# A change to a kernel

A Trainium2 kernel in raw Bass. Each change is traced through the code before it is run; then its result is given, and at the end why.

## The inputs

From the reference program:

~~~python
kernel_name = 'mk_sandwich_d2_jaxref_r8_529ce3'
~~~

The reference program's inputs, by name, type and shape:

~~~text
L0_attn_x: float32 [2, 1024, 128]
L0_attn_w_rms_mix: float32 [128]
L0_attn_w_rms_ffn: float32 [128]
L0_attn_Wg: float32 [128, 128]
L0_attn_bg: float32 [128]
L0_attn_Wv: float32 [128, 128]
L0_attn_bv: float32 [128]
L0_attn_Wd: float32 [128, 128]
L0_attn_bd: float32 [128]
L0_attn_W_gate: float32 [128, 384]
L0_attn_W_up: float32 [128, 384]
L0_attn_W_out: float32 [384, 128]
L0_ffn_Wqkv: float32 [6, 128, 3072]
L0_ffn_q_scale: float32 [6, 64]
L0_ffn_k_scale: float32 [6, 64]
L0_ffn_Wo: float32 [6, 1024, 128]
L0_ffn_ln_g: float32 [6, 128]
L0_ffn_ln_b: float32 [6, 128]
L0_ffn_W1: float32 [6, 128, 682]
L0_ffn_b1: float32 [6, 682]
L0_ffn_W2: float32 [6, 341, 128]
L0_ffn_b2: float32 [6, 128]
L1_attn_W_qkv: float32 [384, 128]
L1_attn_W_out: float32 [128, 128]
L1_ffn_gate_w: float32 [128, 8]
L1_ffn_Wg: float32 [8, 128, 256]
L1_ffn_Wu: float32 [8, 128, 256]
L1_ffn_Wd: float32 [8, 256, 128]
~~~

## The kernel

This version passes the check below. Parts that the changes do not touch are left out, as marked.

~~~python
import concourse.bass as bass
import numpy as np
from concourse import mybir
from contextlib import ExitStack
F32 = mybir.dt.float32
BF16 = mybir.dt.bfloat16
ALU = mybir.AluOpType
ACT = mybir.ActivationFunctionType
AX = mybir.AxisListType
P = 128
B, S, D = 2, 1024, 128
NT = S // P
HALF = 512
NH = S // HALF
DEPTH, HEADS, DH, WIN = 6, 16, 64, 32
PAIRS = HEADS // 2
CH = 4
CB = NT // CH
KW = WIN + P
FA = 384
FI = 341
FJ = [128, 128, FI - 256]
NE, EI, TOPK = 8, 256, 128
LH, LC = 16, 8
NEG = -2.0 ** 100
STAGES = "ABCD"
LAYERS = 6
class Flow:
    def __init__(self, ctx, nc, name):
        self.sem = ctx.enter_context(nc.semaphore(name))
        self.used = 0
    def take(self, n=1):
        self.used += n
        return self.used
    def peek(self, n):
        return self.used + n
    def settle(self, eng):
        if self.used:
            eng.sem_inc(self.sem, -self.used)
        self.used = 0
def mixed_layers_kernel(nc, a, out, stages):
    ctx = ExitStack()
    with ctx:
        def sb(name, shape, dt=F32):
            return ctx.enter_context(nc.sbuf_tensor(name, shape, dt))
        def flow(name):
            return Flow(ctx, nc, name)
        X = sb("X", [P, B * NT, D])
        XT = sb("XT", [P, B, S])
        XN = sb("XN", [P, S])
        YT = sb("YT", [P, S])
        NTOK = sb("NTOK", [P, NT, D])
        XS = sb("XS", [P, S])
        XS1 = sb("XS1", [P, S])
        ident = sb("ident", [P, P])
        identb = sb("identb", [P, P], BF16)
        bandmask = sb("bandmask", [P, 2, 2, 2 * WIN], BF16)
        minus_half = sb("minus_half", [P, 8])
        eps_tile = sb("eps_tile", [P, 4])
        NTOK1 = sb("NTOK1", [P, NT, D])
        bn, bn1 = sb("bn", [P, NT, 6]), sb("bn1", [P, NT, 6])
        mv, mv1 = sb("mv", [P, NT, 2]), sb("mv1", [P, NT, 2])
        ms, ms1 = sb("ms", [P, NT]), sb("ms1", [P, NT])
        ve, ve1 = sb("ve", [P, NT]), sb("ve1", [P, NT])
        rstd, rstd1 = sb("rstd", [P, NT]), sb("rstd1", [P, NT])
        nmr = sb("nmr", [P, NT])
        NTOKk, bnk, mvk = (NTOK, NTOK1), (bn, bn1), (mv, mv1)
        msk, vek, rstdk = (ms, ms1), (ve, ve1), (rstd, rstd1)
        WQ = sb("WQ", [P, PAIRS * 384])
        WO = sb("WO", [P, PAIRS, D])
        W1 = sb("W1", [P, 2 * FI])
        W2 = sb("W2", [P, 3, D])
        PL = sb("PL", [P, 9])
        QKS = sb("QKS", [P, 2, 256])
        COS0 = sb("COS0", [P, NT, 256])
        SIN0 = sb("SIN0", [P, NT, 256])
        COSL = sb("COSL", [P, NT, 256])
        SINL = sb("SINL", [P, NT, 256])
        COSL1 = sb("COSL1", [P, NT, 256])
        SINL1 = sb("SINL1", [P, NT, 256])
        QKT = sb("QKT", [P, 2, WIN + S])
# ... lines 82 to 88 stand in the diff
        R2 = sb("R2", [P, CB, 256])
        R2B = sb("R2B", [P, CB, 256])
        RR = sb("RR", [P, CB, 256])
        QK = sb("QK", [P, 2, CB, 2, P])
        NMX = sb("NMX", [P, 4])
        PB = sb("PB", [P, 2, 4, 2 * WIN])
        PSUMS = sb("PSUMS", [P, 2, 4])
        RO = sb("RO", [P, 2, 4])
        RKB = sb("RKB", [32 + B * NE, HALF], BF16)
        BIG = sb("BIG", [P, PAIRS * S])
        OTS = BIG[:, :].rearrange("p (h s) -> p h s", h=PAIRS)
        PS = ctx.enter_context(nc.psum_tensor("PS", [P, 8, HALF], F32))
        x_loaded, mask_loaded, stage_a_loaded, tables_loaded, wq_loaded, s_out = (
            ctx.enter_context(nc.semaphore(n)) for n in
            ("x_loaded", "mask_loaded", "stage_a_loaded", "tables_loaded", "wqkv_loaded", "out_written"))
        def bank_tiles(bank, t):
            return PS[:, bank + t // 4, (t % 4) * P:(t % 4 + 1) * P]
        made = flow("constants_made")
        W3 = BIG[:, 0:3 * D].rearrange("p (k n) -> p k n", k=3)
        WGA = BIG[:, 384:384 + FA]
        WUA = BIG[:, 768:768 + FA]
        WOA = BIG[:, 1152:1152 + FA].rearrange("p (j n) -> p j n", j=3)
        PA = BIG[:, 1536:1541]
        bandmask_f32 = BIG[:, 7168:7168 + 3 * KW].rearrange("p (m k) -> p m k", m=3)
        with nc.Block() as block:
            @block.sync
            def _(sp):
                sp.dma_start(X[:, :, :], a["x"].rearrange("(t p) d -> p t d", p=P)).then_inc(x_loaded, 16)
                sp.dma_start(bandmask_f32, a["bandmask"]).then_inc(mask_loaded, 16)
                for dst, name in ((W3, "w3"), (WGA, "wga"), (WUA, "wua"), (WOA, "woa"), (PA, "pa")):
                    sp.dma_start(dst, a[name]).then_inc(stage_a_loaded, 16)
                sp.dma_start(COS0[:, :, :], a["cos"]).then_inc(tables_loaded, 16)
                sp.dma_start(SIN0[:, :, :], a["sin"]).then_inc(tables_loaded, 16)
                scales = a["qks"][0:1, :, :].partition_broadcast(P)
                sp.dma_start(QKS[:, :, :], scales.rearrange("p o k n -> p (o k) n")).then_inc(tables_loaded, 16)
                sp.dma_start(WQ[:, :], a["wqkv"][0, :, :]).then_inc(wq_loaded, 16)
                sp.wait_ge(x_loaded, 16)
                sp.wait_ge(mask_loaded, 16)
                sp.wait_ge(stage_a_loaded, 5 * 16)
            @block.scalar
            def _(act):
                act.wait_ge(mask_loaded, 16)
                for g in range(4):
                    rows, keys = slice(WIN * g, WIN * g + WIN), slice(WIN * g, WIN * g + 2 * WIN)
                    tiles = bandmask[rows, :, :, :].rearrange("p v t k -> p (v t) k")
                    nc.scalar.activation(tiles[:, 0, :], bandmask_f32[rows, 0, keys], ACT.Copy)
                    nc.scalar.activation(tiles[:, 1:4, :], bandmask_f32[rows, 1, keys].unsqueeze(1)
                                         .to_broadcast([WIN, 3, 2 * WIN]), ACT.Copy)
            @block.gpsimd
            def _(pool):
                pool.memset(ident[:, :], 0.0).then_inc(made.sem, 1)
                pool.memset(identb[:, :], 0.0).then_inc(made.sem, 1)
                pool.memset(minus_half[:, :], -0.5)
                pool.memset(VS[0:WIN, 0, 0, :], 0.0)
                pool.memset(QKT[:, 1, 0:WIN], 0.0)
                pool.wait_ge(made.sem, made.take(2))
                for m in (ident, identb):
                    pool.affine_select(out=m[:, :], in_=m[:, :], compare_op=ALU.not_equal, fill=1.0,
                                       base=0, pattern=[[-1, P]], channel_multiplier=1)
                made.settle(pool)
        to_tokens = flow("tile_transposed_to_tokens")
        stats_in = flow("bn_stats_done")
        aggr_in = flow("mean_var_done")
        var_in = flow("variance_ready")
        rstd_in = flow("rstd_ready")
        ntok_in = flow("normalised_tile_ready")
        nfeat_in = flow("normalised_half_in_psum")
        res_in = flow("normalised_tile_for_residual")
        rstd_first = flow("rstd_of_first_part_ready")
        shift_first = flow("shift_of_first_part_ready")
        ntok_first = flow("normalised_tile_of_first_part_ready")
        class Part:
            def __init__(self, tokens=None, features=None, dst=None, scale=1.0, residual=None):
                self.tokens, self.features, self.dst = tokens, features, dst
                self.scale, self.residual = scale, residual
            def source(self, k, t):
                return self.tokens(t) if self.tokens is not None else bank_tiles(4 * k, t)
        def norm(*parts, rms=False, eps=1e-5):
            split = len(parts) > 1
            with nc.Block() as block:
# ... lines 169 to 190 left out
                def _(dve):
                    def statistics(k, part, tiles):
# ... lines 193 to 202 left out
                        if rms:
# ... lines 204 to 206 left out
                            nc.vector.scalar_tensor_tensor(ve[:, cols], ms[:, cols], eps, mv[:, cols, 1],
                                                           ALU.add, ALU.add).then_inc(var_in.sem, 1)
                        else:
                            nc.vector.tensor_scalar(ve[:, cols], mv[:, cols, 1], eps, None, ALU.add)\
# ... lines 211 to 234 left out
                    for k, part in enumerate(parts):
                        if part.residual is not None:
                            ready = ntok_first if split and k == 0 else res_in
                            dve.wait_ge(ready.sem, ready.take(NT))
                            nc.vector.tensor_tensor(part.residual, part.residual, NTOKk[k][:, :, :], ALU.add)
# ... lines 240 to 246 left out
                def _(pool):
                    for k in range(len(parts)):
                        done = rstd_first if split and k == 0 else rstd_in
                        for h in range(NH):
                            cols = slice(4 * h, 4 * h + 4)
                            pool.wait_ge(var_in.sem, var_in.take())
                            nc.gpsimd.tensor_tensor(rstdk[k][:, cols], vek[k][:, cols], minus_half[:, 0:4],
# ... lines 254 to 278 left out
        def x_tiles(b):
            return lambda t: X[:, bass.ds(b * NT + t, 1), :].rearrange("p o d -> p (o d)")
        def x_batch(b):
            return X[:, bass.ds(b * NT, NT), :]
# ... lines 283 to 285 left out
        if "A" in stages:
# ... lines 287 to 293 left out
            SGA = SQ[:, :, :, :].rearrange("p k a b -> p k (a b)")
# ... lines 295 to 304 left out
            with nc.Block() as block:
# ... lines 306 to 323 left out
                def _(dve):
                    def operands(b, h):
# ... lines 326 to 330 left out
                        nc.vector.tensor_scalar(SCA[b][:, cols], SCA[b][:, cols], 0.998, 0.001,
                                                ALU.mult, ALU.add).then_inc(scan_in.sem, 1)
                    def scan(b):
                        dve.wait_ge(scan_in.sem, scan_in.take(4))
                        nc.vector.tensor_tensor_scan(YTa[b], SCA[b], SCX[b], 0.0, ALU.mult, ALU.add)\
                            .then_inc(scan_in.sem, 1)
                    def residual(b):
                        dve.wait_ge(scan_in.sem, scan_in.take())
                        nc.vector.tensor_tensor(X1[b], YTa[b], XSa[b][:, :], ALU.add)
# ... lines 340 to 355 left out
            with nc.Block() as block:
# ... lines 357 to 391 left out
                def _(dve):
# ... lines 393 to 401 left out
                    def output(n):
                        b, cols = n // 2, slice(n % 2 * HALF, (n % 2 + 1) * HALF)
                        dve.wait_ge(ffn_in.sem, ffn_in.take())
                        nc.vector.tensor_tensor(YTa[b][:, cols], PS[:, 4 + n, :], X1[b][:, cols], ALU.add)
# ... lines 406 to 417 left out
        if "B" in stages:
# ... lines 419 to 422 left out
            SINs = [t[:, :, :].rearrange("p t (g v d) -> p t g v d", v=2, d=DH // 2) for t in SINk]
            R2s = [t[:, :, :].rearrange("p j (g v d) -> p j g v d", v=2, d=DH // 2) for t in R2k]
            RRg = RR[:, :, :].rearrange("p j (g d) -> p (j g) d", d=DH)
            QKg = [QK[:, k, :, :, :].rearrange("p j k (h d) -> p (j k h) d", d=DH) for k in range(2)]
# ... lines 427 to 429 left out
            PQ, TQ, SC, PX, PO = PS[:, 0:2, :], PS[:, 2, :], PS[:, 3:5, :], PS[:, 5, :], PS[:, 6:8, :]
# ... lines 431 to 442 left out
            sq_in = flow("squares_ready")
# ... lines 444 to 504 left out
            with nc.Block() as block:
# ... lines 506 to 564 left out
                def _(pe):
                    def project_qk(m):
# ... lines 567 to 575 left out
                        for j in range(CB):
                            t0 = (CB * c + j) * P
                            mm = nc.tensor.matmul(PQ[:, m % 2, j * 256:(j + 1) * 256],
# ... lines 579 to 646 left out
                    def step(g):
# ... lines 648 to 687 left out
                            for h in range(2):
                                nc.tensor.matmul(
                                    SC[:, h, 0:P], identb[:, :],
                                    bandmask[:, 0 if c == 0 else 1, :, :].rearrange("p t k -> p (t k)"),
                                    start=True, stop=False)
                        if there(g):
                            c = g % CH
                            pe.wait_ge(qkt_in.sem, qkt_in.take())
                            for t in range(2):
                                for w in range(4):
                                    for h in range(2):
                                        rows = slice(DH * h, DH * h + DH)
                                        t0 = window_start(c, w, t)
                                        mm = nc.tensor.matmul(
                                            SC[WIN * w:WIN * w + WIN, h, DH * t:DH * t + DH],
                                            QKT[rows, 0, WIN + t0:2 * WIN + t0],
                                            QKT[rows, 1, t0:t0 + 2 * WIN],
                                            start=False, stop=t == 1)
                            mm.then_inc(sc_in.sem, 1)
                        if there(g - 3):
                            c = (g - 3) % CH
                            if g - 3 > 0:
                                pe.wait_ge(o_free.sem, o_free.take())
                            for w in range(4):
                                for t in range(2):
                                    for h in range(2):
                                        keys = slice(2 * WIN * t, 2 * WIN * t + 2 * WIN)
                                        vals = VX if w % 2 else VS
                                        cols = 256 + P * h + WIN * w
                                        mm = nc.tensor.matmul(
                                            PO[DH * h:DH * h + DH, t, WIN * w:WIN * w + WIN],
                                            vals[keys, c, w // 2, DH * h:DH * h + DH],
                                            XB[keys, (g - 1) % CH, cols:cols + WIN],
                                            start=True, stop=True)
                            mm.then_inc(o_ps.sem, 1)
                        if ffn:
                            feed_forward(*ffn, g)
                    def settle():
                        for f in (*vs_dma, qk_in, pn_in, sc_free, qkt_in, xs_dma, wq_in, vp_in, o_free,
                                  layer_pe, shift_in, ntok_in, xn_in, gelu_free, xo_in):
                            f.settle(pe)
                    for g in range(-3, TOTAL + 4):
                        step(g)
                    pe.wait_ge(sc_free.sem, sc_free.take())
                    pe.wait_ge(o_free.sem, o_free.take())
                    pe.wait_ge(xo_in.sem, xo_in.take(NH))
                    settle()
                @block.scalar
                def _(act):
                    def feed_forward(l, b, g):
                        def shift(h):
                            act.wait_ge(x_in.sem, x_in.take())
                            first = 1 if h == 0 else 0
                            nc.scalar.activation(
                                YT[D // 2:P, h * HALF + first:(h + 1) * HALF],
                                XT[D // 2:P, b, h * HALF - 1 + first:(h + 1) * HALF - 1],
                                ACT.Copy).then_inc(shift_in.sem, 1)
                        def affine(h):
                            act.wait_ge(nfeat_in.sem, nfeat_in.take())
                            nc.scalar.activation(XN[:, h * HALF:(h + 1) * HALF], PS[:, FEAT[h], :],
                                                 ACT.Identity, scale=PL[:, 0:1], bias=PL[:, 1:2])\
                                .then_inc(xn_in.sem, 1)
                        def gelu(i):
                            w, j = FJ[i % 3], i % 3
                            act.wait_ge(gate_in.sem, gate_in.take())
                            nc.scalar.activation(GL[i % 2][0:w, :], GU[i % 2][0][0:w, :], ACT.Gelu,
                                                 bias=PL[0:w, 5 + j:6 + j]).then_inc(gelu_in.sem, 1)
                        if b == 0:
                            act.wait_ge(layer_act.sem, layer_act.take())
                        nc.scalar.activation(eps_tile[0:1, 0:1], minus_half[0:1, 0:1], ACT.Gelu)
                        shift(0)
                        affine(0)
                        shift(1)
                        if there(g + 4):
                            squares(g + 4)
                        gelu(0)
                        gelu(1)
                        affine(1)
                        for i in range(2, 6):
                            gelu(i)
# ... lines 768 to 775 stand in the diff
                        nc.scalar.activation(
                            OTS[:, pair, c * CB * P:(c + 1) * CB * P]
                            .rearrange("p (j t q) -> p t j q", j=CB, t=2),
                            PO[:, :, 0:P].rearrange("p t (j q) -> p t j q", j=CB), ACT.Copy)\
                            .then_inc(o_free.sem, 1)
                    def step(g):
                        values, probs = there(g), there(g - 2)
                        if there(g):
                            c = g % CH
                            act.wait_ge(qkt_ps.sem, qkt_ps.take())
                            nc.scalar.activation(
                                QKT[:, :, WIN + c * CB * P:WIN + (c + 1) * CB * P],
                                TQ.rearrange("p (k s) -> p k s", k=2), ACT.Copy).then_inc(qkt_in.sem, 1)
                        if there(g - 4) and not feed_forward_at(g - 1):
                            outputs(g - 4)
                        if values or probs:
                            cols = slice(0 if values else 256, 512 if probs else 256)
                            act.wait_ge(vp_ps.sem, vp_ps.take())
                            nc.scalar.activation(XB[:, g % CH, cols], PX[:, cols], ACT.Copy)\
                                .then_inc(vp_in.sem, 1)
                        if there(g + 3) and not feed_forward_at(g - 1):
                            squares(g + 3)
                        if there(g):
                            act.wait_ge(nmx_in.sem, nmx_in.take())
                            for h in range(2):
                                for t in range(2):
                                    u = 2 * h + t
                                    ex = nc.scalar.activation(PB[:, g % 2, u, :],
                                                              SC[:, h, DH * t:DH * t + DH], ACT.Exp,
                                                              bias=NMX[:, u:u + 1],
                                                              accum_out=PSUMS[:, g % 2, u:u + 1])
                            ex.then_inc(sc_free.sem, 1)
                        if feed_forward_at(g):
                            outputs(g - 3)
                            feed_forward(*feed_forward_at(g), g)
                    for g in range(-3, TOTAL + 4):
                        step(g)
                    for f in (proj_in, qkt_ps, vp_ps, o_ps, nmx_in, layer_act, x_in, nfeat_in, gate_in):
                        f.settle(act)
                @block.vector
                def _(dve):
                    def feed_forward(l, b):
                        def residual(h):
                            dve.wait_ge(wo_in.sem, wo_in.take())
                            cols = slice(h * HALF, (h + 1) * HALF)
                            nc.vector.tensor_tensor(XT[:, b, cols], XT[:, b, cols], PS[:, WOUT[h], :], ALU.add)\
                                .then_inc(x_in_dve.sem, 1)
                            dve.wait_ge(x_in_dve.sem, x_in_dve.take())
                            dve.sem_inc(x_in.sem, 1)
                            nc.vector.tensor_copy(YT[0:D // 2, cols], XT[0:D // 2, b, cols])\
                                .then_inc(shift_in.sem, 1)
                        def statistics(h):
                            dve.wait_ge(to_tokens.sem, to_tokens.take())
                            for t, tile in tokens_of(h):
                                nc.vector.bn_stats(bn[:, t, :], tile).then_inc(stats_in.sem, 1)
                            for t, tile in tokens_of(h):
                                dve.wait_ge(stats_in.sem, stats_in.take())
                                nc.vector.bn_aggr(mv[:, t, :], bn[:, t, :]).then_inc(aggr_in.sem, 1)
                            dve.wait_ge(aggr_in.sem, aggr_in.take(4))
                            nc.vector.tensor_scalar(ve[:, 4 * h:4 * h + 4], mv[:, 4 * h:4 * h + 4, 1],
                                                    1e-5, None, ALU.add).then_inc(var_in.sem, 1)
                        def normalise(h):
                            dve.wait_ge(rstd_in.sem, rstd_in.take())
                            for t, tile in tokens_of(h):
                                nc.vector.tensor_scalar(NTOK[:, t, :], tile, mv[:, t, 0:1],
                                                        rstd[:, t:t + 1], ALU.subtract, ALU.mult)\
                                    .then_inc(ntok_in.sem, 1)
                        def gated(i):
                            h, j, w = i // 3, i % 3, FJ[i % 3]
                            dve.wait_ge(gelu_in.sem, gelu_in.take())
                            dve.wait_ge(up_in.sem, up_in.take())
                            nc.vector.scalar_tensor_tensor(
                                HB[0:w, j, h * HALF:(h + 1) * HALF], GU[i % 2][1][0:w, :],
                                PL[0:w, 2 + j:3 + j], GL[i % 2][0:w, :], ALU.add, ALU.mult)\
                                .then_inc(gelu_free.sem, 1)
                        def add_out(h):
                            dve.wait_ge(wo_in.sem, wo_in.take())
                            cols = slice(h * HALF, (h + 1) * HALF)
                            nc.vector.scalar_tensor_tensor(XT[:, b, cols], PS[:, DOWN[h], :], PL[:, 8:9],
                                                           XT[:, b, cols], ALU.add, ALU.add)\
                                .then_inc(xo_in.sem, 1)
                        if b == 0:
                            dve.wait_ge(layer_dve.sem, layer_dve.take())
                        residual(0)
                        statistics(0)
                        normalise(0)
                        residual(1)
                        statistics(1)
                        gated(0)
                        normalise(1)
                        for i in range(1, 4):
                            gated(i)
                        add_out(0)
                        gated(4)
                        gated(5)
                        add_out(1)
                    def step(g):
                        if there(g + 2):
                            l, b, pair, c = where(g + 2)
                            t = slice(CB * c, CB * c + CB)
                            qk = PQ[:, g % 2, :].rearrange("p (j n) -> p j n", j=CB)
                            qk5 = qk.rearrange("p j (g v d) -> p j g v d", v=2, d=DH // 2)
                            if (g + 2) % (B * SLOT) == 0:
                                if l > 0:
                                    dve.wait_ge(table_in.sem, table_in.take(2))
                                if 0 < l < LAYERS - 1:
# ... lines 882 to 888 stand in the diff
                            dve.wait_ge(sc_free.sem, g)
                            nc.vector.reciprocal(RO[:, k, :], PSUMS[:, k, :]).then_inc(ro_in.sem, 1)
                        if there(g + 2):
                            nc.vector.tensor_tensor(
                                R2s[g % 2].rearrange("p j g v d -> p (j g) v d"),
                                qk5[:, :, :, ::-1, :].rearrange("p j g v d -> p (j g) v d"),
                                SINs[l % 2][:, t, :, :, :].rearrange("p j g v d -> p (j g) v d"), ALU.mult)\
                                .then_inc(rot_in.sem, 1)
                        if there(g - 1):
                            dve.wait_ge(ro_in.sem, ro_in.take())
                            nc.vector.tensor_tensor(
                                PB[:, k, :, :], PB[:, k, :, :],
                                RO[:, k, :].unsqueeze(2).to_broadcast([P, 4, 2 * WIN]), ALU.mult)\
                                .then_inc(pn_in.sem, 1)
                        def maxima():
                            dve.wait_ge(sc_in.sem, sc_in.take())
                            nc.vector.tensor_reduce(
                                NMX[:, :].rearrange("p (h t) -> p h t", h=2),
                                SC[:, :, 0:P].rearrange("p h (t k) -> p h t k", t=2),
                                AX.X, ALU.max, negate=True).then_inc(nmx_in.sem, 1)
                        tail = feed_forward_at(g - 1)
                        if there(g) and not tail:
                            maxima()
                        if there(g + 1):
                            dve.wait_ge(rr_in.sem, rr_in.take())
                            nc.vector.scalar_tensor_tensor(QKg[(g + 1) % 2], RN[:, (g + 1) % 2, :].unsqueeze(2)
                                                           .to_broadcast([P, 8, DH]), 1e12, RRg,
                                                           ALU.min, ALU.mult)\
                                .then_inc(qk_in.sem, 1)
                        if tail:
                            feed_forward(*tail)
                            if there(g):
                                maxima()
                    for g in range(-3, TOTAL + 4):
                        step(g)
                    for f in (rr_in, table_in, sq_in, sc_in, ro_in, layer_dve, wo_in, x_in_dve, to_tokens,
                              stats_in, aggr_in, rstd_in, gelu_in, up_in):
                        f.settle(dve)
                @block.gpsimd
                def _(pool):
                    def feed_forward(l, b):
                        def inverse_deviation(h):
                            pool.wait_ge(var_in.sem, var_in.take())
                            nc.gpsimd.tensor_tensor(rstd[:, 4 * h:4 * h + 4], ve[:, 4 * h:4 * h + 4],
                                                    minus_half[:, 0:4], ALU.pow).then_inc(rstd_in.sem, 1)
                        tables = b == 0 and l + 1 < LAYERS
                        if tables:
                            pool.wait_ge(qks_in.sem, qks_in.take())
                            make_table(nc.gpsimd, l + 1, 0)
                        for h in range(NH):
                            inverse_deviation(h)
                        if tables:
                            make_table(nc.gpsimd, l + 1, 1)
                    def step(g):
                        if there(g + 1):
                            pool.wait_ge(rot_in.sem, rot_in.take())
                            if g + 1 > 0:
                                pool.wait_ge(qk_in.sem, g + 1)
                            nc.gpsimd.tensor_tensor(RR[:, :, :], R1k[(g + 1) % 2][:, :, :], R2k[(g + 1) % 2][:, :, :],
                                                    ALU.add)\
# ... lines 949 to 955 stand in the diff
                    for g in range(-3, TOTAL + 4):
                        step(g)
                    for f in (rot_in, n2_in, var_in, qks_in):
                        f.settle(pool)
            norm(*[Part(features=XT[:, b, :], residual=x_batch(b)) for b in range(B)])
        if "C" in stages:
            WC = BIG[:, 0:384]
            WOC = BIG[:, 384:512]
            HM = BIG[:, 512:516]
            BDM = BIG[:, 640:768]
            CAU = BIG[:, 768:896]
            QM = BIG[:, 3200:3200 + S].rearrange("p (t j s) -> p t j s", j=4, s=P)
            AM = [r[:, :, :].rearrange("p a b -> p (a b)").rearrange("p (g n) -> p g n", g=4)
                  for r in (COS0, XT)]
            ONES = SIN0[:, 4:8, :].rearrange("p a b -> p (a b)")
            CMASK = SQ[:, 0, :, :].rearrange("p g d -> p (g d)").rearrange("p (j n) -> p j n", n=P)
            VM = [r[:, :, :].rearrange("p a b -> p (a b)").rearrange("p (j n) -> p j n", n=P)
                  for r in (R1, R2)]
            layer_c = flow("stage_c_weights_in")
            qv_ps = flow("qv_tile_in_psum")
            qv_in = flow("qv_tile_copied")
            qv_free = flow("qv_bank_copied")
            k_ps = flow("k_in_psum")
            kmx_in = flow("k_max_ready")
            ke_in = flow("k_exp_ready")
            ke_pe = flow("k_exp_ready_for_transposes")
            z_in = flow("k_cumulated")
            qs_in = flow("q_softmax_step")
            qe_in = flow("q_shifted")
            qx_in = flow("q_exp_ready")
            qn_in = flow("q_normalised")
            qt_ps = flow("q_transposed")
            ket_in = flow("k_token_major_ready")
            qp_in = flow("q_scaled_ready")
            kt_ps = flow("k_transposed")
            qm_in = flow("q_by_head_ready")
            qm_used = flow("q_by_head_used")
            a_ps = flow("scores_in_psum")
            a_in = flow("scores_masked")
            st_ps = flow("state_update_in_psum")
            bdt_in = flow("state_update_masked")
            bd_in = flow("state_ready")
            oc_ps = flow("linear_out_in_psum")
            vm_in = flow("values_masked")
            vm_used = flow("masked_values_used")
            oct_in = flow("linear_out_feature_major")
            yc_ps = flow("projection_in_psum")
            with nc.Block() as block:
                @block.sync
                def _(sp):
                    for dst, n in ((WC, "wc"), (WOC, "woc"), (HM, "headmask"), (BDM, "blockdiag"),
                                   (CAU, "causal"), (CMASK, "colmask")):
                        sp.dma_start(dst, a[n]).then_inc(layer_c.sem, 16)
                    sp.wait_ge(layer_c.sem, layer_c.take(96))
                    layer_c.settle(sp)
                @block.vector
                def _(dve):
                    nc.vector.memset(ONES, 1.0)
            SINGLE = "p a b -> p (a b)"
            KEk = [r[:, 0:4, :].rearrange(SINGLE) for r in (COSL, COSL1)]
            ZRk = [r[:, 4:8, :].rearrange(SINGLE) for r in (COSL, COSL1)]
            KETk = [r[:, 0:4, :].rearrange("p a (c n) -> p (a c) n", n=P) for r in (SINL, SINL1)]
            QPk = [r[:, 4:8, :].rearrange(SINGLE) for r in (SINL, SINL1)]
            QVk = [BIG[:, o:o + NT * 256].rearrange("p (t n) -> p t n", n=256) for o in (1152, 4224)]
            SQ8k = [q[:, :, 0:P].rearrange("p t (h c) -> p t h c", c=LC) for q in QVk]
            BDk = [[BIG[:, o:o + P] for o in offsets] for offsets in ((896, 7296), (7424, 7552))]
            BDTk = [BIG[:, o:o + P] for o in (1024, 7680)]
            XBC = XB[:, :, :].rearrange("p c n -> p (c n)")
            XNk, ZEk, YTk = (XN[:, :], XBC[:, 0:S]), (XS, XS1), (YT[:, :], XS[:, :])
            OCTk = [SIN0[:, 0:4, :].rearrange(SINGLE), XN[:, :]]
            qk3 = [(r[:, 0, 0:P], r[:, 0, P:2 * P], r[:, 1, 0:P]) for r in (RR, R1B)]
            norm(*[Part(tokens=x_tiles(b), dst=XNk[b]) for b in range(B)])
            with nc.Block() as block:
                @block.tensor
                def _(pe):
                    def keys(b):
                        for h in range(NH):
                            mm = nc.tensor.matmul(PS[:, h, :], WC[:, 256:384], XNk[b][:, h * HALF:(h + 1) * HALF],
                                                  start=True, stop=True)
                        mm.then_inc(k_ps.sem, 1)
# ... lines 1036 to 1100 left out
                def _(dve):
                    def max_k(b):
                        dve.wait_ge(k_ps.sem, k_ps.take())
                        nc.vector.tensor_reduce(NMX[:, b:b + 1], PS[:, 0:2, :], AX.XY, ALU.max, negate=True)\
                            .then_inc(kmx_in.sem, 1)
                    def shift_q(b):
                        qh = qk3[b][0].rearrange("p (t h) -> p t h", h=LH)
                        dve.wait_ge(qv_in.sem, qv_in.take())
                        nc.vector.tensor_reduce(qh, SQ8k[b], AX.X, ALU.max).then_inc(qs_in.sem, 1)
# ... lines 1110 to 1116 left out
                    def cumulate_k(b):
                        dve.wait_ge(ke_in.sem, ke_in.take())
                        nc.vector.tensor_tensor_scan(ZRk[b], ONES, KEk[b], 0.0, ALU.mult, ALU.add)\
                            .then_inc(z_in.sem, 1)
                    def normalise_q(b):
                        qsum, qr = qk3[b][1:]
                        dve.wait_ge(qx_in.sem, qx_in.take())
                        nc.vector.tensor_reduce(qsum.rearrange("p (t h) -> p t h", h=LH), SQ8k[b], AX.X, ALU.add)\
# ... lines 1125 to 1135 left out
                    def invert_z(b):
                        dve.wait_ge(z_in.sem, z_in.take())
                        nc.vector.tensor_scalar(ZEk[b][:, :], ZRk[b], 1e-9, None, ALU.add).then_inc(z_in.sem, 1)
# ... lines 1139 to 1163 left out
            with nc.Block() as block:
# ... lines 1165 to 1218 left out
                def _(dve):
                    for i in range(TILES):
# ... lines 1221 to 1231 left out
                        if i < TILES - B:
# ... lines 1233 to 1236 left out
                            nc.vector.tensor_tensor(BDk[b][(t + 1) % 2], BDk[b][t % 2], BDTk[b], ALU.add)\
# ... lines 1238 to 1277 left out
        if "D" in stages:
# ... lines 1279 to 1298 left out
            SGD, GSD, HD, HTD = SQ[:, 0, 0:4, :].rearrange("p a b -> p (a b)"), R1[:, 0, :], \
# ... lines 1300 to 1347 left out
            with nc.Block() as block:
# ... lines 1349 to 1364 left out
                def _(dve):
# ... lines 1366 to 1368 left out
                    for b in range(B):
                        dve.wait_ge(lg_ps.sem, lg_ps.take())
                        nc.vector.tensor_reduce(msk[b][:, :], pl[b], AX.X, ALU.max).then_inc(lg_in.sem, 1)
# ... lines 1372 to 1375 left out
                    for b in range(B):
                        dve.wait_ge(lx_in.sem, lx_in.take())
                        nc.vector.tensor_reduce(vek[b][:, :], LEk[b], AX.X, ALU.add).then_inc(lg_in.sem, 1)
# ... lines 1379 to 1387 left out
            with nc.Block() as block:
# ... lines 1389 to 1410 left out
                def _(dve):
# ... lines 1412 to 1438 left out
                    nc.vector.tensor_reduce(LEAST, MERGED, AX.X, ALU.min).then_inc(top_in.sem, 1)
                    nc.vector.tensor_reduce(TAKEN, AHEAD, AX.X, ALU.add).then_inc(top_in.sem, 1)
# ... lines 1441 to 1443 left out
                    nc.vector.tensor_scalar(OFFSET[second, :], TAKEN[second, :], -1.0, float(TOPK),
                                            ALU.mult, ALU.add).then_inc(top_in.sem, 1)
                    dve.wait_ge(top_in.sem, top_in.take(3))
                    nc.vector.tensor_reduce(COUNT, ABOVE, AX.X, ALU.add).then_inc(top_in.sem, 1)
                    nc.vector.tensor_tensor_scan(PREFIX, ONESD, EQUAL, 0.0, ALU.mult, ALU.add).then_inc(top_in.sem, 1)
# ... lines 1449 to 1454 left out
                    nc.vector.tensor_tensor(SEL, ABOVE, EQUAL, ALU.add).then_inc(top_in.sem, 1)
                    dve.wait_ge(top_in.sem, top_in.take())
                    nc.vector.tensor_tensor_scan(PREFIX, ONESD, SEL, 0.0, ALU.mult, ALU.add).then_inc(top_in.sem, 1)
                    dve.wait_ge(top_in.sem, top_in.take())
                    nc.vector.scalar_tensor_tensor(RK, PREFIX, OFFSET, SEL, ALU.add, ALU.mult).then_inc(rk_in.sem, 1)
                    nc.vector.scalar_tensor_tensor(RKB[:, :], PREFIX, OFFSET, SEL, ALU.add, ALU.mult)
# ... lines 1461 to 1602 left out
        with nc.Block() as block:
            @block.sync
            def _(sp):
                sp.dma_start(out.rearrange("(t p) d -> p t d", p=P), X[:, :, :]).then_inc(s_out, 16)
                sp.wait_ge(s_out, 16)
def _rotary_tables():
    f = np.float32
    half = np.arange(0, DH, 2, dtype=f)
    inv_freq = (f(1.0) / f(10000.0) ** (half / f(DH))).astype(f)
    t = np.arange(S, dtype=f)
    freqs = t[:, None] * inv_freq[None, :]
    base = ((half + f(0.4 * DH)) / f(1.4 * DH)).astype(f)
# ... lines 1615 to 1630 left out
def kernel(**inputs):
# ... lines 1632 to 1642 left out
    swapped = qks.reshape(DEPTH, 4, 2, DH // 2)[:, :, ::-1].reshape(DEPTH, 256)
# ... lines 1644 to 1681 left out
~~~

## The check

Each version is built for the chip and then run in the instruction-level simulator with its race detector on. The run must end, and the outputs must be finite and agree with the reference within bounds. A version can fail by a data race, a semaphore race, a deadlock, NaN or inf, wrong values, a read of memory that it has not written, or a refusal by the build. The simulator fills memory that was never written with NaN and refuses most reads of bytes that still belong to an earlier tile.

## Change 1, to the kernel above

~~~diff
--- before.py
+++ after.py
@@ -82,7 +82,7 @@
         XB = sb("XB", [P, CH, 512])
         VS = sb("VS", [P, CH, CB, P])
         SQ = sb("SQ", [P, 2, 8, DH])
-        N2 = sb("N2", [P, 2, 8])
+        N2 = sb("N2", [P, 4, 8])
         RN = sb("RN", [P, 2, 8])
         R1 = sb("R1", [P, CB, 256])
         R1B = sb("R1B", [P, CB, 256])
@@ -768,8 +768,10 @@
                         nc.scalar.activation(eps_tile[0:1, 1:2], minus_half[0:1, 0:1], ACT.Exp)
                     def squares(m):
                         act.wait_ge(proj_in.sem, proj_in.take())
-                        nc.scalar.activation(SQ[:, m % 2, :, :].rearrange("p g d -> p (g d)"),
-                                             PQ[:, m % 2, :], ACT.Square).then_inc(sq_in.sem, 1)
+                        nc.scalar.activation(SQ[:, m % 2, 7, :], PQ[:, m % 2, 7 * DH:], ACT.Square,
+                                             accum_out=N2[:, m % 4, 7:8])
+                        nc.scalar.activation(SQ[:, m % 2, 0:7, :].rearrange("p g d -> p (g d)"),
+                                             PQ[:, m % 2, 0:7 * DH], ACT.Square).then_inc(sq_in.sem, 1)
                     def outputs(m):
                         l, b, pair, c = where(m)
                         act.wait_ge(o_ps.sem, o_ps.take())
@@ -882,7 +884,7 @@
                                     dve.sem_inc(qks_free.sem, 1)
                             dve.wait_ge(sq_in.sem, sq_in.take())
                             nc.vector.tensor_tensor(R1k[g % 2][:, :, :], qk, COSk[l % 2][:, t, :], ALU.mult)
-                            nc.vector.tensor_reduce(N2[:, g % 2, :], SQ[:, g % 2, :, :], AX.X, ALU.add)\
+                            nc.vector.tensor_reduce(N2[:, g % 4, 0:7], SQ[:, g % 2, 0:7, :], AX.X, ALU.add)\
                                 .then_inc(n2_in.sem, 1)
                         k = (g - 1) % 2
                         if there(g - 1):
@@ -949,7 +951,7 @@
                                 .then_inc(rr_in.sem, 1)
                         if there(g + 2):
                             pool.wait_ge(n2_in.sem, n2_in.take())
-                            nc.gpsimd.tensor_tensor(RN[:, g % 2, :], N2[:, g % 2, :], minus_half[:, :],
+                            nc.gpsimd.tensor_tensor(RN[:, g % 2, :], N2[:, g % 4, :], minus_half[:, :],
                                                     ALU.pow)
                         if feed_forward_at(g - 1):
                             feed_forward(*feed_forward_at(g - 1))
~~~

### Trace

1. Hunks in order.
 - `N2` grows from `[P, 2, 8]` to `[P, 4, 8]`, 64 bytes more per partition.
 - ACT `squares(m)` becomes two activations. The first squares group 7 of `PQ[:, m % 2]` into `SQ[:, m % 2, 7, :]` with `accum_out=N2[:, m % 4, 7:8]`. The second squares groups 0 to 6 and increments `sq_in`.
 - DVE `tensor_reduce` now writes `N2[:, g % 4, 0:7]` from `SQ[:, g % 2, 0:7, :]` and increments `n2_in`.
 - Pool `pow` reads `N2[:, g % 4, :]` and writes `RN[:, g % 2, :]`.

2. Legality and space. 64 bytes is small. A ScalarE accumulator output into SBUF is a form the kernel already uses, in `accum_out=PSUMS[:, g % 2, u:u + 1]`. `PQ[:, m % 2, 7 * DH:]` is columns 448 to 511, 64 fp32 inside one bank. `0:7 * DH` is 448 columns and matches 7×64. The reduce has output `[P, 7]` from `[P, 7, 64]`. The pool operands are SBUF `[P, 8]`, with `minus_half` of width 8. All shapes agree.

3. Semaphore counts. `squares` still takes one `proj_in` and gives one `sq_in`. DVE takes one `sq_in` and gives one `n2_in`, and Pool takes one. The first activation carries no increment. The Trainium skill states that ScalarE's queue is strict FIFO, and the two activations read the same bank on one engine and write disjoint bytes. The signal on the second follows the accumulator write provided completion follows queue order. No count differs.

4. Does `m` in `squares` mean the same as `g` in the consumers? ACT calls `squares(g + 3)` under `there(g + 3)`, or `squares(g + 4)` inside a feed-forward, so `m` is the item number. DVE consumes under `there(g + 2)` with `where(g + 2)`, so its item is `g + 2`, and Pool's pow also sits under `there(g + 2)`. Modulo 2, `g` and `g + 2` agree, so `PQ[:, g % 2]`, `SQ[:, g % 2]` and `RN[:, g % 2]` pick the right half. Modulo 4 they differ by two.

5. First trips by hand.
 - ACT, g=-3: `squares(0)` writes `N2[:, 0, 7]`.
 - DVE, g=-2, item 0: `-2 % 4 = 2`, so it writes `N2[:, 2, 0:7]`.
 - Pool, g=-2, item 0: reads `N2[:, 2, 0:8]`. Column 7 of slot 2 is first written by `squares(2)`.
 - ACT, g=-2: `squares(1)` writes `N2[:, 1, 7]`; DVE and Pool at g=-1 use slot 3, whose column 7 belongs to `squares(3)`.

6. Could `squares(2)` run before Pool's first pow? It is issued at ACT g=-1 and reads `PQ[:, 0, :]`, the bank of item 0. Item 0's values in that bank are still read by DVE at g=-2, by the `R1k` multiply and, later, by the `R2s` multiply through `qk5`. The reduce that increments `n2_in` sits between them on DVE. Projection 2 has to come after that `R2s` read; the exact wait in `project_qk` is left out. So `n2_in` is raised before the second read of the bank, and Pool is released before item 2 can be projected, squared and accumulated. Pool's first pow reads an unwritten column 7 on the ordinary schedule. No printed line presets `N2`.

7. What follows? The unwritten column is NaN in the simulator, so `pow(NaN, -0.5)` gives NaN in `RN[:, 0, 7]`. The next use is `scalar_tensor_tensor(QKg..., 1e12, RRg, ALU.min, ALU.mult)`. Whether `min` drops a NaN is not stated by the Trainium skill, but the NaN is already in `RN`, on the way to the output.

8. Middle trip. For item 10, g=8: ACT wrote slot 2, while DVE and Pool use slot 0, whose column 7 holds item 8's norm, or item 12's if ACT is ahead. The last group would be scaled by another item's norm: finite but wrong.

9. Is ACT's write for item m+2 ordered after Pool's read at item m? Both touch slot `(m + 2) % 4`, column 7. ACT at step m-1 passes `qkt_ps` for item m-1, which leads back through `qk_in` to `rr_in` of item m-1. Pool issues that add before the pow of item m in the same step, so this chain does not cover the pow. Other waits of `project_qk` are left out. A race is possible here, but the accesses that form it come after the first NaN read.

10. Weighing. The index mismatch between `m % 4` and `g % 4` is certain on every trip. The first consequence in time is Pool's pow on never-written bytes, which puts NaN into `RN`. A race on the same column and wrong norms come later. The forecast is a failure by NaN.

Verdict before the run: it produces NaN or inf (chance of passing: 3 in 100).

### Result

The version read memory that it had not written, or went out of bounds.

~~~text
RuntimeError: Attempt to read data for sbuf tensor N2 (id: 46) accessed memory that's partially uninitialized
~~~

## Trying a fix

Steps 4 and 5 found this fault: `N2` is the tensor of the message, and its partially unwritten bytes fit column 7 of slot 2 at Pool's first pow. For item `m = g + 2`, ACT must write slot `g % 4`, which is `(m + 2) % 4`.

~~~diff
--- before.py
+++ after.py
@@ -770,5 +770,5 @@
                         act.wait_ge(proj_in.sem, proj_in.take())
                         nc.scalar.activation(SQ[:, m % 2, 7, :], PQ[:, m % 2, 7 * DH:], ACT.Square,
-                                             accum_out=N2[:, m % 4, 7:8])
+                                             accum_out=N2[:, (m + 2) % 4, 7:8])
                         nc.scalar.activation(SQ[:, m % 2, 0:7, :].rearrange("p g d -> p (g d)"),
                                              PQ[:, m % 2, 0:7 * DH], ACT.Square).then_inc(sq_in.sem, 1)
~~~

Item 0 now puts column 7 into slot 2, where DVE and Pool look for it. The path `sq_in`, `n2_in` orders the read. Reuse comes four items later: ACT has then passed `qkt_ps` of item m, behind Pool's `rr_in` add, which follows the pow of item m. This holds at `squares(g + 4)` too. No count or size changes. The remaining risk is that the detector does not credit the unsignalled accumulator write or pow by queue order, though the softmax sums use that form. Chance of passing: 90 in 100.

The patched version passed the check.

The run confirms that filling the slot the consumers read clears the refusal and that the outputs agree with the reference; the patched version was not run on a chip. It cures the fault and adds no wait, and every part of the change stays. The try's order for the reuse of a slot, like the chain of step 9, runs from `qk_in` to `qkt_ps` through lines of the tensor engine that are left out; the passed run supports it, but the printed code does not show it whole. "ACT must write slot `g % 4`" is too narrow: `(g + 2) % 4` in DVE's reduce and Pool's `pow` would also make the three meet, though no printed run shows it.

## Why change 1 failed

The rule comes from the code: a slot index has to be the same function of the item in every engine that fills or reads the slot. Before the change `g % 2` equals (g + 2) % 2, and the reduce alone wrote all eight columns that Pool read, so the step number could stand for the item.

A chip would be harmed (not run): the code gives the last group of each item a stale value or another item's sum.

The trace in hindsight. The verdict was right about the cause, but not about the form: the simulator stopped at the read. Steps 4 and 5 decided it; recounted, items 0 and 1 use ACT slots 0 and 1 against consumer slots 2 and 3.

Step 7's "`pow(NaN, -0.5)` gives NaN in `RN[:, 0, 7]`" did not come about: the read of `N2` was refused first. Step 10 repeats it in "puts NaN into `RN`".

Step 6 rests on the left-out wait of `project_qk`, and shows Pool released, not finished; the result supports its conclusion. Step 8's item 10 recounts correctly: slot 2 against slot 0.

Step 9 is wrong that the accesses of its race come after the first NaN read, and step 10 repeats it: for m = 0 the pair is that very read of slot 2 and the write by `squares(2)`. Whether the two race is not settled by the message. The patched version lacks that pair, since slot (m + 2) % 4, which Pool reads for item m, is next written by `squares(m + 4)`.

To carry over. When a rotating buffer's depth changes, work out each engine's index in terms of the item and check that they agree: offsets that agree modulo 2 need not agree modulo 4. Where one slot is filled by two engines, check that every column read was written in that same slot.
